# A change to a kernel

A Trainium2 kernel in raw Bass. Each change is traced through the code before it is run; then its result is given, and at the end why.

## The inputs

From the reference program:

~~~python
kernel_name = 'mk_cond_seq_d1_seqx_r4_af4df1'
~~~

The reference program's inputs, by name, type and shape:

~~~text
x: float32 [16, 256, 256]
cond_1024: float32 [16, 256]
L0_cond_ln_g: float32 [256]
L0_cond_ln_b: float32 [256]
L0_cond_Wg: float32 [256, 256]
L0_cond_bg: float32 [256]
L0_cond_Wb: float32 [256, 256]
L0_cond_bb: float32 [256]
L0_cond_Wqkv: float32 [768, 256]
L0_cond_bqkv: float32 [768]
L0_cond_Wp: float32 [256, 256]
L0_cond_bp: float32 [256]
L0_cond_W1: float32 [1024, 256]
L0_cond_b1: float32 [1024]
L0_cond_W2: float32 [256, 1024]
L0_cond_b2: float32 [256]
~~~

## The kernel

This version passes the check below. Parts that the changes do not touch are left out, as marked.

~~~python
from contextlib import ExitStack
import concourse.bass as bass
from concourse import mybir
F32 = mybir.dt.float32
F32R = mybir.dt.float32r
F16 = mybir.dt.float16
BF16 = mybir.dt.bfloat16
ALU = mybir.AluOpType
ACT = mybir.ActivationFunctionType
AX = mybir.AxisListType
P = 128
B, N, D, H = 16, 256, 256, 16
HD = D // H
KT = D // P
TT = N // P
HH = H // 2
EPS = 1e-5
MAX_ROW = P - 2
PART_ROW = (0, 4, 1, 5)
VC = 2 * HD
LAG = 3
PR = 8
# ... lines 23 to 29 stand in the diff
S_OT1, S_OT0 = 5, 13
def cond_block(nc, x, condT, vectors, WgT, WbT, WqkvT, WpT, bp, out):
    with ExitStack() as ctx:
        def sb(name, shape, dt=F32):
            return ctx.enter_context(nc.sbuf_tensor(name, shape, dt))
        def pb(name):
            return ctx.enter_context(nc.psum_tensor(name, [P, 512], F32))
        def sem(name):
            return ctx.enter_context(nc.semaphore(name))
        wqkv = sb("wqkv", [P, KT, 3 * D])
        wqkv_h = sb("wqkv_h", [P, KT, 3 * D], F32R)
        wqkv_l = sb("wqkv_l", [P, KT, 3 * D], F32R)
        wp = sb("wp", [P, KT, D])
        wp_h = sb("wp_h", [P, KT, D], F32R)
        wp_l = sb("wp_l", [P, KT, D], F32R)
        wg = sb("wg", [P, KT, D])
        wb = sb("wb", [P, KT, D])
        cond = sb("cond", [P, KT, B])
        vrows = sb("vrows", [7 * KT, P])
        vecs = sb("vecs", [P, 7, KT])
        row = sb("row", [1, D])
        bias_cols = sb("bias_cols", [P, KT, P])
        bias_b = sb("bias_b", [P, D])
# ... lines 53 to 60 stand in the diff
        gb_hl = sb("gb_hl", [P, 2 * D], F32R)
        pick = sb("pick", [P, B])
        pick_b = sb("pick_b", [P, P], F32R)
        xa = sb("xa", [P, NX, TT, D])
        stats = sb("stats", [P, TT, 6])
        mv = sb("mv", [P, TT, 2])
        pause = sb("pause", [P, 1])
        vare = sb("vare", [P, 2, TT])
# ... lines 69 to 76 stand in the diff
        qk_h = sb("qk_h", [P, 2, 2, 2, N], F32R)
        qk_l = sb("qk_l", [P, 2, 2, 2, N], F32R)
        qst = sb("qst", [P, 2, H, N], F32R)
        kst = sb("kst", [P, 2, H, N], F32R)
        v_st = sb("v_st", [P, 2, TT, H, VC])
# ... lines 82 to 94 left out
        h1b = sb("h1b", [P, TT, D])
        y = sb("y", [P, 2, TT, D])
        st_ps = [pb("st0"), pb("st1")]
# ... lines 98 to 126 stand in the diff
        gbl_ready = sem("gbl_ready")
        gb_zero = sem("gb_zero")
# ... lines 129 to 132 left out
        bias_done = sem("bias_done")
        bias_ready = sem("bias_ready")
        consts_ready = sem("consts_ready")
        v_step = sem("v_step")
        rstd_ready = sem("rstd_ready")
        xn_ready = sem("xn_ready")
        xdb_ready = sem("xdb_ready")
        xnT_done = sem("xnT_done")
# ... lines 141 to 147 stand in the diff
        kh_ready = sem("kh_ready")
        ql_ready = sem("ql_ready")
        kl_ready = sem("kl_ready")
# ... lines 151 to 172 left out
        def wait(eng, s, value):
            if value > 0:
                eng.wait_ge(s, value)
        def raw(ap):
            return ap.bitcast(F32)
        def has(a):
            return 0 <= a < B
        def first(a):
            return a == 0
        def half(a):
            return a // 2
        def par(a):
# ... lines 185 to 191 stand in the diff
        out_t = out.rearrange("b (p t) d -> b p t d", p=P)
# ... lines 193 to 229 stand in the diff
                    sp.wait_ge(gbl_ready, 1)
                    sp.wait_ge(gb_zero, 1)
                    sp.dma_start(raw(gb_hl[B:2 * B, :]), raw(gb_l[:])).then_inc(gbl_in, 16)
# ... lines 233 to 238 stand in the diff
        @block.gpsimd
        def _(pool):
            pool.memset(ident[:], 0.0).then_inc(ident_zero, 1)
# ... lines 242 to 244 left out
            def maxima(a, g):
# ... lines 246 to 249 left out
                for r, m in ((0, m_h), (1, m_l)):
                    pool.dma_start(raw(qst[MAX_ROW + r:MAX_ROW + 1 + r, p, g * HH:(g + 1) * HH, :])
                                 .rearrange("a h (t n) -> a (h t) n", t=TT),
                                 raw(m[:, g, :])).then_inc(max_in[g][p], 16)
            def norm_x(a):
                wait(pool, rstd_ready, 1 * a + 1)
                wait(pool, xnT_done, 1 * a)
# ... lines 257 to 272 left out
            def step(b):
                for h in range(H):
                    if h == 4:
                        one, two = has(b + 3), has(b - 2)
                        if one:
                            wait(pool, v_step, 3 * (b + 3) + 3)
                            wait(pool, xn_ready, 1 * (b + 3))
                        if two:
                            wait(pool, ln2_step, 4 * (b - 2) + 3)
                            wait(pool, y_ready, 1 * (b - 2))
                        which = slice(0 if one else 1, 2 if two else 1)
                        pool.tensor_tensor(rstd[:, which], vare[:, which], minus_half[:, which],
                                           ALU.pow).then_inc(rstd_ready, 1)
                    if h == 2 and has(b - 2):
                        wait(pool, gb_done, 1 * (b - 3) + 1)
                        pool.tensor_copy(pick_b[:], pick[:, b - 2:b - 1].broadcast_to([P, P])).then_inc(pick_b_ready, 1)
                    if h == 3:
                        maxima(b, 1)
                    if h == 10:
                        maxima(b + 1, 0)
                    if h == 6 and has(b - 2):
                        wait(pool, gb_ready, 1 * (b - 2) + 1)
                        wait(pool, h1_ready, 1 * (b - 2) + 1)
                        wait(pool, y_ready, 1 * (b - 3) + 1)
# ... lines 297 to 315 stand in the diff
        def _(act):
            def high_h(a):
                if not has(a):
                    return
                wait(act, hT_ready, 1 * a + 1)
                wait(act, v_done, 1 * (a - 2) + 1)
                nc.scalar.activation(hT_h[:, par(a)], hT[:], ACT.Copy).then_inc(hTh_ready, 1)
            def high_max(a, g, ps):
                wait(act, mT_done, 2 * a + g + 1)
                wait(act, max_in[g][1 - par(a)], 32 * half(a - 1) + 32)
                nc.scalar.activation(m_h[:, g, :], ps[0:HH * TT, 0:P], ACT.Copy, scale=-1.0).then_inc(mh_ready, 1)
            def high_q(a):
                if not has(a):
                    return
                wait(act, q_done, 1 * a + 1)
                wait(act, stack_in[1][par(a)], 16 * NSTK * half(a))
                wait(act, stack_in[0][par(a)], 16 * NSTK * half(a))
                for g in range(KT):
                    o = nc.scalar.activation(qk_h[:, par(a), 0, g, :], m0[:, g * N:(g + 1) * N],
                                             ACT.Identity, bias=vecs[:, 4, g:g + 1])
                o.then_inc(qh_ready, 1)
            def high_k(a):
                if not has(a):
                    return
                wait(act, k_done, 1 * a + 1)
                for g in range(KT):
                    o = nc.scalar.activation(qk_h[:, par(a), 1, g, :], m1[:, g * N:(g + 1) * N],
                                             ACT.Identity, bias=vecs[:, 5, g:g + 1])
                o.then_inc(kh_ready, 1)
# ... lines 345 to 350 left out
            def step(b):
                for h in range(H):
# ... lines 353 to 356 left out
                    if h == S_GB + 1 and has(b - 2):
                        wait(act, gb_done, 1 * (b - 2) + 1)
                        wait(act, y_ready, 1 * (b - 3) + 1)
                        nc.scalar.activation(gb[:], pv_ps[0][:], ACT.Copy).then_inc(gb_ready, 1)
# ... lines 361 to 368 left out
                    if h == S_AT + 1 and has(b - 1):
                        wait(act, attT_done, 1 * (b - 1) + 1)
                        wait(act, proj_done, 1 * (b - 2) + 1)
                        nc.scalar.activation(aT_h[:].rearrange("p k n -> p (k n)"), pv_ps[1][:],
                                             ACT.Copy).then_inc(aTh_ready, 1)
                    if h == S_VH and has(b + 1):
# ... lines 375 to 377 left out
                        nc.scalar.activation(v_st[:, par(a), :, :, 0:HD],
                                             m0[:].rearrange("p (t h d) -> p t h d", t=TT, h=H),
                                             ACT.Copy).then_inc(v_ready, 1)
# ... lines 381 to 396 stand in the diff
                        wait(act, st_done, i + 1)
# ... lines 398 to 413 stand in the diff
            def maximum(a, h):
                if not has(a):
                    return
                wait(dve, sa_done, 16 * a + h + 1)
                wait(dve, mT_done, 2 * (a - 2) + h // HH + 1)
# ... lines 419 to 423 left out
            def low_max(a, g):
                if not has(a):
                    return
                wait(dve, mh_ready, 2 * a + g + 1)
                dve.scalar_tensor_tensor(out=m_l[:, g, :], in0=(m1, pv_ps[0])[g][0:HH * TT, 0:P], scalar=-1.0,
                                         in1=m_h[:, g, :], op0=ALU.mult, op1=ALU.subtract).then_inc(ml_ready, 1)
            def normalise(a, g, stage):
# ... lines 431 to 433 left out
                if stage == 0:
                    wait(dve, o_done, 2 * a + g + 1)
                    dve.reciprocal(rec[:, g], sums[:, :, :, HD:HD + 1]).then_inc(rec_ready, 1)
                if stage == 1:
                    wait(dve, rec_ready, 2 * a + g + 1)
                    wait(dve, attT_done, 1 * (a - 1) + 1)
                    dve.tensor_tensor(att[:, :, g * P:(g + 1) * P].rearrange("p t (h d) -> p t h d", h=HH),
                                      sums[:, :, :, 0:HD], rec[:, g].broadcast_to([P, TT, HH, HD]),
                                      ALU.mult).then_inc(att_ready, 1)
            def low_qk(a, t, ps, hi_ready, lo_ready):
                if not has(a):
                    return
                wait(dve, hi_ready, 1 * a + 1)
                if t == 0:
                    wait(dve, stack_in[1][par(a)], 16 * NSTK * half(a))
                    wait(dve, stack_in[0][par(a)], 16 * NSTK * half(a))
                for g in range(KT):
                    o = dve.scalar_tensor_tensor(out=qk_l[:, par(a), t, g, :], in0=ps[:, g * N:(g + 1) * N],
                                                 scalar=vecs[:, 4 + t, g:g + 1], in1=qk_h[:, par(a), t, g, :],
                                                 op0=ALU.add, op1=ALU.subtract)
                o.then_inc(lo_ready, 1)
            def norm1(a, stage):
# ... lines 456 to 462 stand in the diff
                if stage == 1:
                    wait(dve, v_step, 3 * a + 1)
                    dve.memset(pause[:], 0.0)
                    for t in range(TT):
                        o = dve.bn_aggr(mv[:, t, :], stats[:, t, :])
                    o.then_inc(v_step, 1)
                if stage == 2:
                    wait(dve, v_step, 3 * a + 2)
                    dve.tensor_scalar(vare[:, 0], mv[:, :, 1], EPS, None, ALU.add).then_inc(v_step, 1)
                if stage == 3:
                    wait(dve, rstd_ready, 1 * a + 1)
                    wait(dve, xnT_done, 1 * a)
                    for t in range(TT):
# ... lines 476 to 485 stand in the diff
                wait(dve, aTh_ready, 1 * a + 1)
                dve.tensor_tensor(aT_l[:].rearrange("p k n -> p (k n)"), pv_ps[1][:],
                                  aT_h[:].rearrange("p k n -> p (k n)"), ALU.subtract).then_inc(aTl_ready, 1)
            def residual(a, stage):
                if not has(a):
                    return
                if stage == 0:
# ... lines 493 to 495 left out
                    dve.tensor_tensor(h1[:].rearrange("p t n -> p (t n)"), m1[:],
                                      xbuf(a).rearrange("p t n -> p (t n)"), ALU.add).then_inc(h1_ready, 1)
# ... lines 498 to 508 left out
                if stage == 3:
                    wait(dve, ln2_step, 4 * a + 2)
                    dve.tensor_scalar(vare[:, 1], mv2[:, :, 1], EPS, None, ALU.add).then_inc(ln2_step, 1)
                if stage == 4:
                    wait(dve, y_out[par(a)], 16 * half(a))
# ... lines 514 to 518 left out
                if stage == 5:
                    wait(dve, ln2_step, 4 * a + 4)
                    wait(dve, rstd_ready, 1 * a + 6)
                    wait(dve, h1b_ready, 1 * a + 1)
                    for t in range(TT):
                        o = dve.scalar_tensor_tensor(out=y[:, par(a), t, :], in0=y[:, par(a), t, :],
                                                     scalar=rstd[:, 1, t:t + 1], in1=h1b[:, t, :],
# ... lines 526 to 544 stand in the diff
                    (1, 0): [lambda: residual(b - 2, 1)],
                    (2, 0): [lambda: residual(b - 2, 2)],
                    (2, 1): [lambda: low_max(b, 1)],
                    (3, 0): [lambda: residual(b - 2, 3), lambda: norm1(b + 3, 0)],
                    (3, 1): [lambda: norm1(b + 3, 1)],
                    (4, 1): [lambda: norm1(b + 3, 2)],
                    (5, 1): [lambda: low_qk(b + 2, 0, m0, qh_ready, ql_ready)],
                    (6, 0): [lambda: normalise(b - 1, 1, 0)],
                    (6, 1): [lambda: low_qk(b + 2, 1, m1, kh_ready, kl_ready)],
# ... lines 554 to 569 stand in the diff
                    maximum(b + 1, h)
                    for part in between.get((h, 1), []):
                        part()
            dve.memset(ones[:], 1.0).then_inc(consts_ready, 1)
            dve.memset(minus_half[:], -0.5).then_inc(consts_ready, 1)
# ... lines 575 to 602 stand in the diff
            def mm(o, l, r, start, stop):
                return nc.tensor.matmul(o, l, r, start=start, stop=stop)
            def parts(o, l_h, l_l, r_h, r_l, k):
                for n, (l, r) in enumerate(((l_h, r_h), (l_l, r_h), (l_h, r_l))):
                    last = mm(o, l, r, k == 0 and n == 0, k == KT - 1 and n == 2)
                return last
            def project_qk(a, t, ps, done, quarter):
                p, g, k = par(a), quarter // KT, quarter % KT
                c = t * D + g * P
                o = parts(ps[:, g * N:(g + 1) * N], wqkv_h[:, k, c:c + P], wqkv_l[:, k, c:c + P],
                          hT_h[:, p, k, :], hT_l[:, p, k, :], k)
                if quarter == 3:
                    o.then_inc(done, 1)
# ... lines 616 to 622 left out
            def project_out(quarter):
                t, k = quarter // KT, quarter % KT
                o = parts(m1[:, t * D:(t + 1) * D], aT_h[:, k, t * P:(t + 1) * P],
                          aT_l[:, k, t * P:(t + 1) * P], wp_h[:, k, :], wp_l[:, k, :], k)
                if quarter == 3:
                    o.then_inc(proj_done, 1)
            def scores_max(a, h):
# ... lines 630 to 637 stand in the diff
                for t in range(TT):
                    o = mm(sa_ps[h % 2][:, t * N:(t + 1) * N], qst[0:MAX_ROW, p, h, t * P:(t + 1) * P],
                           kst[0:MAX_ROW, p, h, :], True, True)
                o.then_inc(sa_done, 1)
# ... lines 642 to 648 stand in the diff
                for t in range(TT):
                    o = mm(st_ps[h % 2][:, t * N:(t + 1) * N], kst[:, p, h, t * P:(t + 1) * P],
                           qst[:, p, h, :], True, True)
                o.then_inc(st_done, 1)
            def weigh(b, q):
                p, g, c = par(b), q // 2, q % 2 * N
                wait(pe, exp_done, 16 * b + 4 * q + 4)
# ... lines 656 to 662 stand in the diff
                    wait(pe, ml_ready, 2 * b + 2)
                    wait(pe, gb_ready, 1 * (b - 2) + 1)
                if q == 2:
                    wait(pe, aTl_ready, 1 * b)
                for k in range(TT):
                    for j in range(4):
                        h = 4 * q + j
                        o = mm(pv_ps[g][32 * j:32 * j + VC, c:c + N], v_st[:, p, k, h, :],
                               p32[:, h % PR, k * N:(k + 1) * N], k == 0, k == TT - 1)
# ... lines 672 to 681 left out
            def warm_up(n):
                for _ in range(n):
                    mm(sa_ps[1][:], zeros[:, 0:P], zeros[:], True, True)
            def transpose_max(a, g, ps):
                if not has(a):
# ... lines 687 to 704 stand in the diff
                        scores(b, h)
                    scores_max(b + 1, h)
                    a, j = (b, h - LAG) if h >= LAG else (b - 1, h - LAG + H)
# ... lines 708 to 710 left out
                        out_by_token(b - 1, 1)
                    if h == S_OT0:
                        out_by_token(b, 0)
                    if h == S_MT1 and has(b):
                        wait(pe, att_ready, 2 * (b - 1) + 1)
                        transpose_max(b, 1, pv_ps[0])
                    if h == S_GB and has(b - 2):
                        if first(b - 2):
                            pe.wait_ge(gbl_in, 16)
                        wait(pe, pick_b_ready, 1 * (b - 2) + 1)
                        wait(pe, ml_ready, 2 * min(b, B - 1) + 2)
                        wait(pe, att_ready, 2 * min(b - 1, B - 1) + 1)
                        mm(pv_ps[0][:], pick_b[:], gb_hl[:], True, True).then_inc(gb_done, 1)
                    for quarter in [n for n in range(4) if Q_SLOTS[n] == h and has(b + 2) and not first(b + 1)]:
                        if quarter == 0:
                            wait(pe, hTl_ready, 1 * (b + 2) + 1)
                        project_qk(b + 2, 0, m0, q_done, quarter)
                    for quarter in [n for n in range(4) if K_SLOTS[n] == h and has(b + 2) and not first(b + 1)]:
                        if quarter == 0:
                            wait(pe, h1_ready, 1 * (b - 2) + 1)
                            wait(pe, kl_ready, 1 * (b + 1) + 1)
                        project_qk(b + 2, 1, m1, k_done, quarter)
                    if h == S_MT0 and has(b + 1):
                        wait(pe, h1_ready, 1 * (b - 2) + 1)
                        wait(pe, kl_ready, (1 * (b + 2) + 1) if has(b + 2) else B)
                        transpose_max(b + 1, 0, m1)
                    for quarter in [n for n in range(4) if V_SLOTS[n] == h and has(b + 1)]:
                        if quarter == 0:
                            wait(pe, ql_ready, (1 * (b + 2) + 1) if has(b + 2) else B)
# ... lines 740 to 748 left out
                    for quarter in [n for n in range(4) if P_SLOTS[n] == h and has(b - 1)]:
                        if quarter == 0 and first(b - 1):
                            pe.wait_ge(wpl_ready, 1)
                        if quarter == 0:
                            wait(pe, aTl_ready, 1 * (b - 1) + 1)
                            wait(pe, h1_ready, 1 * (b - 2) + 1)
                            wait(pe, kl_ready, (1 * (b + 2) + 1) if has(b + 2) else B)
# ... lines 756 to 779 stand in the diff
                for m in range(KT):
                    for k in range(KT):
# ... lines 782 to 792 stand in the diff
    import numpy as np
    from concourse.bass_utils import run_bass_kernel_spmd
# ... lines 795 to 818 left out
~~~

## The check

Each version is built for the chip and then run in the instruction-level simulator with its race detector on. The run must end, and the outputs must be finite and agree with the reference within bounds. A version can fail by a data race, a semaphore race, a deadlock, NaN or inf, wrong values, a read of memory that it has not written, or a refusal by the build. The simulator fills memory that was never written with NaN and refuses most reads of bytes that still belong to an earlier tile. The race detector takes semaphore waits and drains, with what follows from them, as order. Queue order serves between TensorE's matmuls and transposes, except in the row-tile case below; on another engine it does not order a compute instruction's write after an earlier compute instruction's read, whatever the distance. It also counts as data races, when nothing orders them, two engines on one PSUM bank and 32-partition quadrant, reads included; two matmuls from different row tiles of one tiling mode into one bank and quadrant; and two Pool instructions in which different Q7 cores both read or both write the same 16 partitions, the cores being counted from each operand's start partition. A wait on an engine's compute instruction covers its earlier compute instructions. Most reads of SBUF or PSUM bytes last written under another tensor's name are refused, padding included.

## Change 1, to the kernel above

~~~diff
--- before.py
+++ after.py
@@ -23,7 +23,8 @@
 Q_SLOTS, K_SLOTS, V_SLOTS, P_SLOTS = (0, 1, 3, 4), (1, 3, 4, 5), (7, 7, 8, 9), (11, 12, 13, 15)
 S_MT1, S_GB, S_AT, S_MT0, S_XT = 1, 3, 8, 8, 11
 S_QH, S_KH, S_VH = 5, 6, 10
-WARM = 14
+WARM = (9, 5)
+PIECE = 2
 NSTK = 8
 NX = 6
 S_O1, S_O0 = 3, 11
@@ -53,8 +54,7 @@
         ones = sb("ones", [P, N])
         ident = sb("ident", [P, P])
         zeros = sb("zeros", [P, 512], BF16)
-        gT = sb("gT", [P, KT, B])
-        bT = sb("bT", [P, KT, B])
+        gb_part = sb("gb_part", [P, KT, B])
         gfull = sb("gfull", [P, KT, B])
         bfull = sb("bfull", [P, KT, B])
         gb_l = sb("gb_l", [B, 2 * D], F32R)
@@ -69,8 +69,6 @@
         rstd = sb("rstd", [P, 2, TT])
         minus_half = sb("minus_half", [P, 2, TT])
         xn = sb("xn", [P, TT, D])
-        gcol = sb("gcol", [P, KT])
-        bcol = sb("bcol", [P, KT])
         hT = sb("hT", [P, KT, N])
         hT_h = sb("hT_h", [P, 2, KT, N], F32R)
         hT_l = sb("hT_l", [P, 2, KT, N], F32R)
@@ -98,29 +96,34 @@
         sa_ps = [pb("sa0"), pb("sa1")]
         pv_ps = [pb("pv0"), pb("pv1")]
         m0, m1 = pb("m0"), pb("m1")
-        small_in = sem("small_in")
-        wqkv_in = sem("wqkv_in")
+        cond_in = sem("cond_in")
+        row_in = sem("row_in")
+        wqk_in = sem("wqk_in")
+        wv_in = sem("wv_in")
         wp_in = sem("wp_in")
-        x_in = [sem("x_in0"), sem("x_in1")]
+        x_in = [sem(f"x_in{i}") for i in range(4)]
         stack_in = [[sem(f"stack_in{g}{p}") for p in range(2)] for g in range(2)]
         max_in = [[sem(f"max_in{g}{p}") for p in range(2)] for g in range(2)]
-        ones_in = sem("ones_in")
-        pad_zero = sem("pad_zero")
+        qpad_ready = sem("qpad_ready")
+        kpad_ready = sem("kpad_ready")
         y_out = [sem("y_out0"), sem("y_out1")]
         gbl_in = sem("gbl_in")
         ident_zero = sem("ident_zero")
         ident_ready = sem("ident_ready")
         zeros_ready = sem("zeros_ready")
         mx_zero = sem("mx_zero")
-        wqkvh_ready = sem("wqkvh_ready")
+        wqkh_ready = sem("wqkh_ready")
+        wvh_ready = sem("wvh_ready")
         wph_ready = sem("wph_ready")
-        wqkvl_ready = sem("wqkvl_ready")
+        wqkl_ready = sem("wqkl_ready")
+        wvl_ready = sem("wvl_ready")
+        v_ones_ready = sem("v_ones_ready")
         wpl_ready = sem("wpl_ready")
         vecT_done = sem("vecT_done")
         vecs_ready = sem("vecs_ready")
         bias_cols_ready = sem("bias_cols_ready")
         gammaT_done = sem("gammaT_done")
-        gT_ready = sem("gT_ready")
+        gbpart_ready = sem("gbpart_ready")
         gfull_ready = sem("gfull_ready")
         gbrow_done = sem("gbrow_done")
         gbh_ready = sem("gbh_ready")
@@ -141,7 +144,6 @@
         hT_ready = sem("hT_ready")
         hTh_ready = sem("hTh_ready")
         hTl_ready = sem("hTl_ready")
-        gcol_ready = sem("gcol_ready")
         q_done = sem("q_done")
         k_done = sem("k_done")
         qh_ready = sem("qh_ready")
@@ -185,7 +187,7 @@
             return a % 2
         def xbuf(a):
             return xa[:, a % NX]
-        def steps(body, first=-2, last=B + 1):
+        def steps(body, first=-1, last=B + 1):
             for b in range(first, last):
                 body(b)
         x_t = x.rearrange("b (p t) d -> b p t d", p=P)
@@ -193,37 +195,41 @@
         block = ctx.enter_context(nc.Block())
         @block.sync
         def _(sp):
+            wqkv_t = WqkvT.rearrange("(k p) n -> p k n", p=P)
             sp.dma_start(xbuf(0), x_t[0]).then_inc(x_in[0], 16)
-            for dst, src in [
-                (vrows[:], vectors),
-                (cond[:], condT.rearrange("(k p) n -> p k n", p=P)),
-                (wg[:], WgT.rearrange("(k p) n -> p k n", p=P)),
-                (wb[:], WbT.rearrange("(k p) n -> p k n", p=P)),
-                (row[:], bp.rearrange("(a n) -> a n", a=1)),
-            ]:
-                sp.dma_start(dst, src).then_inc(small_in, 16)
-            sp.dma_start(wqkv[:], WqkvT.rearrange("(k p) n -> p k n", p=P)).then_inc(wqkv_in, 16)
+            sp.dma_start(vrows[:], vectors).then_inc(cond_in, 16)
+            sp.dma_start(cond[:], condT.rearrange("(k p) n -> p k n", p=P)).then_inc(cond_in, 16)
+            sp.dma_start(wqkv[:, :, 0:2 * D], wqkv_t[:, :, 0:2 * D]).then_inc(wqk_in, 16)
             sp.dma_start(xbuf(1), x_t[1]).then_inc(x_in[1], 16)
             sp.dma_start(wp[:], WpT.rearrange("(k p) n -> p k n", p=P)).then_inc(wp_in, 16)
-            sp.wait_ge(consts_ready, 2)
-            sp.wait_ge(pad_zero, 4)
-            sp.dma_start(raw(kst[MAX_ROW:P]).rearrange("r p h n -> r (p h n)"), ones[:, 0:P]).then_inc(ones_in, 16)
+            sp.dma_start(row[:], bp.rearrange("(a n) -> a n", a=1)).then_inc(row_in, 16)
+            sp.dma_start(wqkv[:, :, 2 * D:3 * D], wqkv_t[:, :, 2 * D:3 * D]).then_inc(wv_in, 16)
+            sp.dma_start(xbuf(2), x_t[2]).then_inc(x_in[2], 16)
+            sp.dma_start(xbuf(3), x_t[3]).then_inc(x_in[3], 16)
             def stack(a, g, t):
                 if not has(a):
                     return
                 wait(sp, st_done, 16 * (a - 2) + HH * (g + 1))
-                wait(sp, (ql_ready, kl_ready)[t], 1 * a + 1)
+                if a < 2 and t == 0:
+                    sp.wait_ge(qpad_ready, 2 * a + g + 1)
+                if a < 2 and t == 1:
+                    sp.wait_ge(kpad_ready, a + 1)
                 s, p = stack_in[g][par(a)], par(a)
                 dst, hi, lo = (qst, kst)[t], qk_h[:, p, t, g, :], qk_l[:, p, t, g, :]
-                for r, src in zip(PART_ROW, (hi, lo, hi, lo) if t == 0 else (hi, hi, lo, lo)):
-                    sp.dma_start(raw(dst[r:P:P // HD, p, g * HH:(g + 1) * HH, :]), raw(src)).then_inc(s, 16)
+                wait(sp, (qh_ready, kh_ready)[t], 1 * a + 1)
+                for n in (0, 2) if t == 0 else (0, 1):
+                    sp.dma_start(raw(dst[PART_ROW[n]:P:P // HD, p, g * HH:(g + 1) * HH, :]), raw(hi)).then_inc(s, 16)
+                wait(sp, (ql_ready, kl_ready)[t], 1 * a + 1)
+                for n in (1, 3) if t == 0 else (2, 3):
+                    sp.dma_start(raw(dst[PART_ROW[n]:P:P // HD, p, g * HH:(g + 1) * HH, :]), raw(lo)).then_inc(s, 16)
             def step(b):
-                stack(b + 1, 1, 0)
-                stack(b + 1, 1, 1)
-                if has(b + 4):
+                if not first(b + 1):
+                    stack(b + 1, 1, 0)
+                    stack(b + 1, 1, 1)
+                if has(b + 4) and has(b):
                     wait(sp, xn_ready, 1 * (b + 2) + 1)
                     wait(sp, h1_ready, 1 * (b - 2) + 1)
-                    sp.dma_start(xbuf(b + 4), x_t[b + 4]).then_inc(x_in[par(b + 4)], 16)
+                    sp.dma_start(xbuf(b + 4), x_t[b + 4]).then_inc(x_in[(b + 4) % 4], 16)
                 stack(b + 2, 0, 0)
                 stack(b + 2, 0, 1)
                 if first(b + 1):
@@ -233,6 +239,8 @@
                 if has(b - 2):
                     wait(sp, y_ready, 1 * (b - 2) + 1)
                     sp.dma_start(out_t[b - 2], y[:, par(b - 2)]).then_inc(y_out[par(b - 2)], 16)
+            stack(0, 0, 0)
+            stack(0, 1, 0)
             steps(step, last=B + 2)
             for p in range(2):
                 sp.wait_ge(y_out[p], 16 * (B // 2))
@@ -297,19 +305,36 @@
                         pool.tensor_tensor(h1b[:], h1[:],
                                            gb[:, D:2 * D].rearrange("p (a n) -> p a n", a=1)
                                            .broadcast_to([P, TT, D]), ALU.add).then_inc(h1b_ready, 1)
-                    if h == 7 and has(b + 3) and not first(b + 3):
+                    if h == 7 and has(b + 3):
                         norm_x(b + 3)
                     if h == 9 and has(b - 1):
                         add_bias(b - 1)
                     if h == 13:
                         low_h(b + 3)
+            def ones_k(p, first_h, last_h):
+                for h in range(first_h, last_h, PIECE):
+                    o = pool.memset(raw(kst[:, p, h:h + PIECE, :]).rearrange("p h n -> p (h n)"), 1.0)
+                return o
+            def rstd_x(a):
+                pool.wait_ge(v_step, 3 * a + 3)
+                pool.tensor_tensor(rstd[:, 0], vare[:, 0], minus_half[:, 0], ALU.pow).then_inc(rstd_ready, 1)
+            ones_k(0, 0, 6)
+            rstd_x(0)
+            pool.wait_ge(xn_ready, 1)
+            ones_k(0, 6, H).then_inc(kpad_ready, 1)
             pool.memset(mx[:].rearrange("p a g c -> p (a g c)"), 0.0).then_inc(mx_zero, 1)
             pool.memset(raw(gb_hl[:]), 0.0).then_inc(gb_zero, 1)
             pool.wait_ge(ident_ready, 1)
             pool.tensor_tensor(pick[:], ident[:, 0:B], ident[:, B:2 * B], ALU.add).then_inc(pick_ready, 1)
-            pool.memset(raw(kst[:, 0]), 0.0).then_inc(pad_zero, 1)
-            step(-3)
-            pool.memset(raw(kst[:, 1]), 0.0).then_inc(pad_zero, 1)
+            ones_k(1, 0, 6)
+            rstd_x(1)
+            ones_k(1, 6, H).then_inc(kpad_ready, 1)
+            pool.memset(v_st[:, :, :, :, HD:VC].rearrange("p a t h d -> p (a t h) d"), D ** 0.5).then_inc(v_ones_ready, 1)
+            pool.wait_ge(wvh_ready, 1)
+            pool.tensor_tensor(wqkv_l[:, :, 2 * D:3 * D], wqkv[:, :, 2 * D:3 * D], wqkv_h[:, :, 2 * D:3 * D],
+                               ALU.subtract).then_inc(wvl_ready, 1)
+            pool.wait_ge(wph_ready, 1)
+            pool.tensor_tensor(wp_l[:], wp[:], wp_h[:], ALU.subtract).then_inc(wpl_ready, 1)
             pool.wait_ge(pick_ready, 1)
             steps(step, last=B + 2)
         @block.scalar
@@ -381,16 +406,14 @@
                     if h == S_XT + 1 and has(b + 3):
                         a = b + 3
                         wait(act, xnT_done, 1 * a + 1)
-                        wait(act, gcol_ready, 1 * a + 1)
                         wait(act, hTl_ready, 1 * a)
                         for k in range(KT):
                             o = nc.scalar.activation(hT[:, k, :], m0[:, k * N:(k + 1) * N], ACT.Identity,
-                                                     bias=bcol[:, k:k + 1], scale=gcol[:, k:k + 1])
+                                                     bias=bfull[:, k, a:a + 1], scale=gfull[:, k, a:a + 1])
                         o.then_inc(hT_ready, 1)
                     if h == S_XT + 2:
                         high_h(b + 3)
-                    if h == 15 and first(b + 2):
-                        high_q(1)
+                    if h == 4 and first(b + 1):
                         high_k(1)
                     if has(b):
                         i = 16 * b + h
@@ -398,16 +421,46 @@
                         if h % 4 == 0:
                             wait(act, pv_done, 4 * b + h // 4 + 1 - PR // 4)
                         nc.scalar.activation(p32[:, h % PR, :], st_ps[h % 2][:], ACT.Exp).then_inc(exp_done, 1)
+            def clear_q(p, g):
+                nc.scalar.activation(qst[:, p, HH * g:HH * (g + 1), :].rearrange("p h n -> p (h n)"),
+                                     ones[:, 0:1].broadcast_to([P, HH * N]), ACT.Copy, scale=0.0).then_inc(qpad_ready, 1)
+            def high_h_direct(a):
+                wait(act, xnT_done, 1 * a + 1)
+                act.wait_ge(gfull_ready, 1)
+                for k in range(KT):
+                    o = nc.scalar.activation(hT_h[:, par(a), k, :], m0[:, k * N:(k + 1) * N], ACT.Identity,
+                                             bias=bfull[:, k, a:a + 1], scale=gfull[:, k, a:a + 1])
+                o.then_inc(hTh_ready, 1)
+            def stack_k0(g):
+                for lo, ready in ((0, kh_ready), (1, kl_ready)):
+                    act.wait_ge(ready, 1)
+                    for r in PART_ROW[2 * lo:2 * lo + 2]:
+                        act.dma_start(raw(kst[r:P:P // HD, 0, g * HH:(g + 1) * HH, :]),
+                                      raw((qk_h, qk_l)[lo][:, 0, 1, g, :])).then_inc(stack_in[g][0], 16)
+            for dst, src in ((wg, WgT), (wb, WbT)):
+                act.dma_start(dst[:], src.rearrange("(k p) n -> p k n", p=P)).then_inc(cond_in, 16)
             act.wait_ge(consts_ready, 1)
-            for p in range(2):
-                nc.scalar.activation(qst[:, p].rearrange("p h n -> p (h n)"),
-                                     ones[:, 0:1].broadcast_to([P, H * N]), ACT.Copy, scale=0.0).then_inc(pad_zero, 1)
-            act.wait_ge(wqkv_in, 16)
-            nc.scalar.activation(wqkv_h[:], wqkv[:], ACT.Copy).then_inc(wqkvh_ready, 1)
-            step(-3)
+            clear_q(0, 0)
+            clear_q(0, 1)
+            act.wait_ge(wqk_in, 16)
+            nc.scalar.activation(wqkv_h[:, :, 0:2 * D], wqkv[:, :, 0:2 * D], ACT.Copy).then_inc(wqkh_ready, 1)
+            high_h_direct(0)
+            clear_q(1, 0)
+            act.wait_ge(vecs_ready, 1)
+            high_q(0)
+            high_k(0)
+            act.wait_ge(kpad_ready, 1)
+            stack_k0(0)
+            high_h_direct(1)
+            stack_k0(1)
+            act.wait_ge(wv_in, 16)
+            nc.scalar.activation(wqkv_h[:, :, 2 * D:3 * D], wqkv[:, :, 2 * D:3 * D], ACT.Copy).then_inc(wvh_ready, 1)
+            high_q(1)
+            clear_q(1, 1)
             act.wait_ge(wp_in, 16)
             nc.scalar.activation(wp_h[:], wp[:], ACT.Copy).then_inc(wph_ready, 1)
-            act.wait_ge(vecs_ready, 1)
+            act.wait_ge(bias_done, 1)
+            nc.scalar.activation(bias_b[:], st_ps[1][:, 0:D], ACT.Copy).then_inc(bias_ready, 1)
             steps(step, last=B + 2)
         @block.vector
         def _(dve):
@@ -456,7 +509,7 @@
                 if not has(a):
                     return
                 if stage == 0:
-                    wait(dve, x_in[par(a)], 16 * (half(a) + 1))
+                    wait(dve, x_in[a % 4], 16 * (a // 4 + 1))
                     for t in range(TT):
                         o = dve.bn_stats(stats[:, t, :], xbuf(a)[:, t, :])
                     o.then_inc(v_step, 1)
@@ -476,10 +529,16 @@
                         o = dve.tensor_scalar(xn[:, t, :], xbuf(a)[:, t, :], mv[:, t, 0:1], rstd[:, 0, t:t + 1],
                                               ALU.subtract, ALU.mult)
                     o.then_inc(xn_ready, 1)
-                if stage == 4:
-                    wait(dve, hT_ready, 1 * a)
-                    dve.tensor_copy(gcol[:], gfull[:, :, a])
-                    dve.tensor_copy(bcol[:], bfull[:, :, a]).then_inc(gcol_ready, 1)
+            def h_direct(a):
+                wait(dve, xnT_done, 1 * a + 1)
+                for k in range(KT):
+                    o = dve.tensor_scalar(hT[:, k, :], m0[:, k * N:(k + 1) * N], gfull[:, k, a:a + 1],
+                                          bfull[:, k, a:a + 1], ALU.mult, ALU.add)
+                o.then_inc(hT_ready, 1)
+            def low_h_direct(a):
+                wait(dve, hTh_ready, 1 * a + 1)
+                wait(dve, hT_ready, 1 * a + 1)
+                dve.tensor_tensor(hT_l[:, par(a)], hT[:], hT_h[:, par(a)], ALU.subtract).then_inc(hTl_ready, 1)
             def low_att(a):
                 if not has(a):
                     return
@@ -526,19 +585,11 @@
                                                      op0=ALU.mult, op1=ALU.add)
                     o.then_inc(y_ready, 1)
             def set_up_rows():
-                dve.wait_ge(vecs_ready, 1)
-                for k in range(KT):
-                    o = dve.tensor_scalar(bias_cols[:, k, :], ones[:, 0:P], vecs[:, 6, k:k + 1], D ** -0.5, ALU.mult, ALU.mult)
-                o.then_inc(bias_cols_ready, 1)
                 dve.wait_ge(gbrow_done, 1)
                 dve.wait_ge(gb_zero, 1)
                 dve.tensor_copy(gb_hl[0:B, :], st_ps[0][0:B, :]).then_inc(gbh_ready, 1)
                 dve.wait_ge(gbh_ready, 1)
                 dve.tensor_tensor(gb_l[:], st_ps[0][0:B, :], gb_hl[0:B, :], ALU.subtract).then_inc(gbl_ready, 1)
-                dve.wait_ge(wph_ready, 1)
-                dve.tensor_tensor(wp_l[:], wp[:], wp_h[:], ALU.subtract).then_inc(wpl_ready, 1)
-                dve.wait_ge(bias_done, 1)
-                dve.tensor_copy(bias_b[:], st_ps[1][:, 0:D]).then_inc(bias_ready, 1)
             def step(b):
                 between = {
                     (0, 0): [lambda: residual(b - 2, 0)],
@@ -554,16 +605,16 @@
                     (7, 0): [lambda: normalise(b - 1, 1, 1)],
                     (8, 1): [lambda: residual(b - 2, 4)],
                     (9, 1): [lambda: low_max(b + 1, 0), lambda: low_att(b - 1)],
-                    (10, 1): [lambda: residual(b - 2, 5), lambda: norm1(b + 3, 4)],
+                    (10, 1): [lambda: residual(b - 2, 5)],
                     (14, 0): [lambda: normalise(b, 0, 0)],
                     (14, 1): [lambda: normalise(b, 0, 1)],
                 }
-                if first(b + 2):
-                    between[(12, 1)] = [set_up_rows]
-                    between[(15, 0)] = [lambda: low_qk(1, 0, m0, qh_ready, ql_ready)]
-                    between[(15, 1)] = [lambda: low_qk(1, 1, m1, kh_ready, kl_ready)]
                 if first(b + 1):
-                    del between[(5, 1)], between[(6, 1)]
+                    for slot in ((3, 0), (3, 1), (4, 1), (5, 1), (6, 1), (9, 1)):
+                        del between[slot]
+                    between[(1, 0)] = [lambda: low_qk(1, 0, m0, qh_ready, ql_ready)]
+                    between[(5, 0)] = [lambda: low_qk(1, 1, m1, kh_ready, kl_ready)]
+                    between[(9, 0)] = [lambda: low_max(0, 0)]
                 for h in range(H):
                     for part in between.get((h, 0), []):
                         part()
@@ -575,28 +626,41 @@
             dve.memset(zeros[:], 0.0).then_inc(zeros_ready, 1)
             for stage in range(3):
                 norm1(0, stage)
-            dve.memset(v_st[:, :, :, :, HD:VC].rearrange("p a t h d -> p (a t h) d"), D ** 0.5).then_inc(consts_ready, 1)
-            dve.wait_ge(small_in, 16 * 5)
             norm1(0, 3)
             dve.wait_ge(vecT_done, 1)
             dve.tensor_copy(vecs[:].rearrange("p v k -> p (v k)"), pv_ps[0][:, 0:7 * KT]).then_inc(vecs_ready, 1)
             dve.wait_ge(gammaT_done, 1)
             dve.wait_ge(vecs_ready, 1)
+            for c, dst in ((1, gb_part), (0, gfull)):
+                for k in range(KT):
+                    o = dve.tensor_scalar(dst[:, k, :], pv_ps[1][:, 16 * k:16 * k + B], vecs[:, 2, k:k + 1],
+                                          vecs[:, c, k:k + 1], ALU.add, ALU.mult)
+                if c:
+                    o.then_inc(gbpart_ready, 1)
+            dve.wait_ge(gbpart_ready, 1)
             for k in range(KT):
-                dve.tensor_scalar(gT[:, k, :], pv_ps[1][:, 16 * k:16 * k + B], vecs[:, 2, k:k + 1], None, ALU.add)
-                o = dve.tensor_scalar(bT[:, k, :], pv_ps[1][:, 32 + 16 * k:32 + 16 * k + B], vecs[:, 3, k:k + 1],
-                                      None, ALU.add)
-            o.then_inc(gT_ready, 1)
-            dve.wait_ge(gT_ready, 1)
-            for k in range(KT):
-                dve.tensor_scalar(gfull[:, k, :], gT[:, k, :], vecs[:, 0, k:k + 1], None, ALU.mult)
-                o = dve.scalar_tensor_tensor(out=bfull[:, k, :], in0=gT[:, k, :], scalar=vecs[:, 1, k:k + 1],
-                                             in1=bT[:, k, :], op0=ALU.mult, op1=ALU.add)
+                o = dve.scalar_tensor_tensor(out=bfull[:, k, :], in0=pv_ps[1][:, 32 + 16 * k:32 + 16 * k + B],
+                                             scalar=vecs[:, 3, k:k + 1], in1=gb_part[:, k, :], op0=ALU.add, op1=ALU.add)
             o.then_inc(gfull_ready, 1)
             dve.wait_ge(gfull_ready, 1)
-            norm1(0, 4)
-            dve.wait_ge(wqkvh_ready, 1)
-            dve.tensor_tensor(wqkv_l[:], wqkv[:], wqkv_h[:], ALU.subtract).then_inc(wqkvl_ready, 1)
+            h_direct(0)
+            low_h_direct(0)
+            dve.wait_ge(wqkh_ready, 1)
+            dve.tensor_tensor(wqkv_l[:, :, 0:2 * D], wqkv[:, :, 0:2 * D], wqkv_h[:, :, 0:2 * D],
+                              ALU.subtract).then_inc(wqkl_ready, 1)
+            for stage in range(3):
+                norm1(1, stage)
+            low_qk(0, 0, m0, qh_ready, ql_ready)
+            norm1(1, 3)
+            low_qk(0, 1, m1, kh_ready, kl_ready)
+            for k in range(KT):
+                o = dve.tensor_scalar(bias_cols[:, k, :], ones[:, 0:P], vecs[:, 6, k:k + 1], D ** -0.5, ALU.mult, ALU.mult)
+            o.then_inc(bias_cols_ready, 1)
+            h_direct(1)
+            low_h_direct(1)
+            set_up_rows()
+            for stage in range(3):
+                norm1(2, stage)
             steps(step, last=B + 2)
         @block.tensor
         def _(pe):
@@ -630,8 +694,6 @@
                 if not has(a):
                     return
                 p = par(a)
-                if first(a) and h == 0:
-                    pe.wait_ge(ones_in, 16)
                 if h % HH == 0:
                     wait(pe, stack_in[h // HH][p], 16 * NSTK * (half(a) + 1))
                 wait(pe, max_done, 16 * a + h - 1)
@@ -642,7 +704,7 @@
             def scores(b, h):
                 p = par(b)
                 if first(b) and h < 2:
-                    pe.wait_ge(bias_ready, 1)
+                    pe.wait_ge((gbl_ready, bias_ready)[h], 1)
                 if h % HH == 0:
                     wait(pe, max_in[h // HH][p], 32 * (half(b) + 1))
                 wait(pe, exp_done, 16 * b + h - 1)
@@ -656,7 +718,7 @@
                 if q == 0:
                     wait(pe, v_ready, 1 * b + 1)
                 if q == 0 and first(b):
-                    pe.wait_ge(consts_ready, 3)
+                    pe.wait_ge(v_ones_ready, 1)
                 if q % 2 == 0:
                     wait(pe, att_ready, 2 * b + g - 1)
                 if q == 0:
@@ -687,18 +749,43 @@
                     return
                 wait(pe, max_done, 16 * a + HH * (g + 1))
                 nc.tensor.transpose(ps[:, 0:P], mx[:, par(a), g, :], ident[:]).then_inc(mT_done, 1)
-            def set_up_rows():
+            def rows_gb():
                 pe.wait_ge(gfull_ready, 1)
                 for i, w in enumerate((gfull, bfull)):
                     for k in range(KT):
                         o = nc.tensor.transpose(st_ps[0][0:B, (2 * i + k) * P:(2 * i + k + 1) * P], w[:, k, :],
                                                 ident[:])
                 o.then_inc(gbrow_done, 1)
+            def rows_bias():
                 pe.wait_ge(wp_in, 16)
+                pe.wait_ge(row_in, 16)
                 pe.wait_ge(bias_cols_ready, 1)
                 for k in range(KT):
                     mm(st_ps[1][:, 0:D], bias_cols[:, k, :], wp[:, k, :], k == 0, False)
                 mm(st_ps[1][:, 0:D], ones[0:1, 0:P], row[:], False, True).then_inc(bias_done, 1)
+            def turn_x(a):
+                wait(pe, xn_ready, 1 * a + 1)
+                for t in range(TT):
+                    for k in range(KT):
+                        o = nc.tensor.transpose(m0[:, k * N + t * P:k * N + (t + 1) * P],
+                                                xn[:, t, k * P:(k + 1) * P], ident[:])
+                o.then_inc(xnT_done, 1)
+            def project_first():
+                for t, ps in ((0, m0), (1, m1)):
+                    for l, r in ((wqkv_h, hT_h), (wqkv_h, hT_l)):
+                        for g in range(KT):
+                            c = t * D + g * P
+                            for k in range(KT):
+                                mm(ps[:, g * N:(g + 1) * N], l[:, k, c:c + P], r[:, 0, k, :],
+                                   r is hT_h and k == 0, False)
+                pe.wait_ge(wqkl_ready, 1)
+                for t, ps, done in ((0, m0, q_done), (1, m1, k_done)):
+                    for g in range(KT):
+                        c = t * D + g * P
+                        for k in range(KT):
+                            o = mm(ps[:, g * N:(g + 1) * N], wqkv_l[:, k, c:c + P], hT_h[:, 0, k, :],
+                                   False, k == KT - 1)
+                    o.then_inc(done, 1)
             def step(b):
                 for h in range(H):
                     if has(b):
@@ -756,24 +843,15 @@
                             wait(pe, ml_ready, 2 * min(b + 1, B - 1) + 1)
                         project_out(quarter)
                     if h == S_XT and has(b + 3):
-                        wait(pe, xn_ready, 1 * (b + 3) + 1)
                         wait(pe, v_ready, 1 * (b + 1) + 1)
-                        if first(b + 2):
-                            pe.wait_ge(ql_ready, 1)
-                        for t in range(TT):
-                            for k in range(KT):
-                                o = nc.tensor.transpose(m0[:, k * N + t * P:k * N + (t + 1) * P],
-                                                        xn[:, t, k * P:(k + 1) * P], ident[:])
-                        o.then_inc(xnT_done, 1)
-                    if h == S_XT and first(b + 2):
-                        set_up_rows()
-                        wait(pe, hTl_ready, 2)
-                        wait(pe, kl_ready, 1)
-                        for quarter in range(4):
-                            project_qk(1, 0, m0, q_done, quarter)
-                        for quarter in range(4):
-                            project_qk(1, 1, m1, k_done, quarter)
-            pe.wait_ge(small_in, 16 * 5)
+                        turn_x(b + 3)
+                    if h < 4 and first(b + 1):
+                        if h == 0:
+                            pe.wait_ge(kl_ready, 1)
+                        project_qk(1, 1, m1, k_done, h)
+            pe.wait_ge(zeros_ready, 1)
+            warm_up(WARM[0])
+            pe.wait_ge(cond_in, 16 * 4)
             pe.wait_ge(ident_ready, 1)
             nc.tensor.transpose(pv_ps[0][:, 0:7 * KT], vrows[:], ident[0:7 * KT, 0:7 * KT]).then_inc(vecT_done, 1)
             for w, c in ((wg, 0), (wb, 32)):
@@ -782,11 +860,19 @@
                         o = mm(pv_ps[1][:, c + 16 * m:c + 16 * m + B], w[:, k, m * P:(m + 1) * P], cond[:, k, :],
                                k == 0, k == KT - 1)
             o.then_inc(gammaT_done, 1)
-            step(-3)
-            pe.wait_ge(zeros_ready, 1)
-            warm_up(WARM)
-            pe.wait_ge(wqkvl_ready, 1)
-            pe.wait_ge(consts_ready, 2)
+            turn_x(0)
+            warm_up(WARM[1])
+            pe.wait_ge(wqkh_ready, 1)
+            pe.wait_ge(hTl_ready, 1)
+            project_first()
+            rows_gb()
+            pe.wait_ge(ql_ready, 1)
+            turn_x(1)
+            rows_bias()
+            pe.wait_ge(hTl_ready, 2)
+            for quarter in range(4):
+                project_qk(1, 0, m0, q_done, quarter)
+            pe.wait_ge(wvl_ready, 1)
             steps(step, last=B + 2)
 def kernel(**inputs):
     import concourse.bacc as bacc
~~~

### Trace

1. The diff, in order.
 - Constants: WARM becomes (9, 5), PIECE = 2.
 - Buffers: gT, bT, gcol and bcol go; gb_part comes.
 - Semaphores: the input semaphores are split (cond_in, row_in, wqk_in, wv_in, four x_in); qpad_ready and kpad_ready replace pad_zero and ones_in; the weight semaphores are split; v_ones_ready and gbpart_ready come; gcol_ready goes.
 - SP: new load order; `stack` waits on pads and splits hi from lo; steps start at b = -1.
 - Pool: fills kst with 1.0, runs rstd_x(0) and rstd_x(1), sets the v_st pad, computes the low parts of the V and output weights.
 - ACT: clear_q, high_h_direct from m0 to hT_h, stack_k0, bias_b copy; hT uses bfull and gfull.
 - DVE: h_direct from m0 to hT, low_h_direct, new gfull/bfull arithmetic, norm1 of 0, 1 and 2 in the prologue.
 - PE: project_first into m0 and m1, turn_x, rows_gb into st_ps[0], rows_bias into st_ps[1], and new waits.

2. Input counts. cond_in gets two SP DMAs (vrows, cond) and two ACT DMAs (wg, wb), 64 in all. PE waits `cond_in, 16 * 4`, the full sum, so no partial meeting of the wait is possible. x_in[a % 4] for a = 0..3 gets 16 each; a = 4 raises x_in[0] to 32, and the wait is 16 * (4 // 4 + 1) = 32; a = 15 waits x_in[3] >= 64, its fourth load. The counts close.

3. Pads. kst now holds 1.0 in every row that the stack DMAs leave alone. PART_ROW with step 8 covers rows congruent to 0, 4, 1 and 5 mod 8. Rows congruent to 2, 3, 6 and 7 stay. Does a 1.0 there add to a score? qst is cleared by clear_q, so 1.0 * 0 = 0; rows 126 and 127 are meant to be 1.0, against the negated maximum. clear_q raises qpad_ready to 1, 2, 3, 4 for (0,0), (0,1), (1,0), (1,1), matching `2 * a + g + 1`. kpad_ready is 1 after half 0 and 2 after half 1; SP uses a + 1 and ACT waits 1 before stack_k0(0). This closes.

4. stack_in for a = 0. SP issues stack(0,0,0) and stack(0,1,0), four DMAs per g; ACT's stack_k0(g) issues four per g. That is 8 * 16 = 128, what scores_max waits for. SP skips stack(0,1,*) by `if not first(b + 1)`, and stack(b + 2, 0, *) begins at a = 1. Nothing is doubled. The a = 2 increments wait for `st_done` 8, which follows PE's wait on 128.

5. Prologue statistics. Does norm1(1, 1) overwrite mv while norm1(0, 3) reads it? h_direct(0) has waited xnT_done 1, which follows xn_ready 1. Does rstd_x(1) overwrite rstd early? Pool waits `xn_ready, 1` first. norm1(2, *) follows h_direct(1)'s wait for xnT_done 2. These close.

6. First use of m0: turn_x(0) transposes into m0 and raises xnT_done to 1. ACT then runs:
 `wait(act, xnT_done, 1 * a + 1)`, `act.wait_ge(gfull_ready, 1)`, and two activations reading `m0[:, k * N:(k + 1) * N]`, then hTh_ready.
 DVE runs: `dve.wait_ge(gfull_ready, 1)`, then in h_direct(0) `wait(dve, xnT_done, 1 * a + 1)` and two tensor_scalar reads of the same m0 columns, then hT_ready.
 m0 is one [P, 512] F32 tensor, so 2 KiB per partition, one bank, and both engines read all 128 partitions. Is one ordered behind the other? ACT never waits hT_ready in high_h_direct. DVE waits hTh_ready only in low_h_direct(0), after its own m0 reads were issued. ACT's waits on wqk_in and gfull_ready come before its reads; gfull_ready is raised before h_direct(0), so it does not cover DVE's reads. The order is missing both ways.

7. Could read against read be harmless? The check counts two engines on one bank and quadrant as a race, reads included. The Trainium skill's PSUM page likewise says that ScalarE and VectorE reading the same bank and quadrant raise a collision and return wrong data. Elsewhere the code orders such pairs: low_qk waits hi_ready before reading ps, low_att waits aTh_ready, low_max waits mh_ready. h_direct has no such wait.

8. The same for a = 1. high_h_direct(1) waits xnT_done 2 and gfull_ready; h_direct(1) waits xnT_done 2. ACT's `stack_k0(0)` before it waits kl_ready 1, which orders it after DVE's low_qk(0, 1), not after h_direct(1). A second unordered pair on m0.

9. Reuse of hT: h_direct(1) writes hT after low_h_direct(0) read it on DVE. PE waited `hTl_ready, 1` before turn_x(1), and h_direct(1) waits its xnT_done 2, so this closes. turn_x(1) over m0 waits ql_ready 1, which follows both reads of the Q product.

10. project_first. For m0 the order is hT_h: g = 0 with k = 0 (start) and k = 1, then g = 1 with k = 0 (start) and k = 1; then hT_l for g = 0 and g = 1 with start False; then wqkv_l. Both g ranges lie in one bank: columns 0:256 and 256:512. Per the PSUM page, a start matmul clears the written bits of the whole 2 KiB bank. The start for g = 1 therefore clears the bits of columns 0:256 while the g = 0 group is still open. The first hT_l matmul for g = 0 then overwrites instead of adding, and the hT_h * wqkv_h product is lost there. The old project_qk finished g = 0 before opening g = 1. So the Q and K products of batch 0, heads 0 to 7, hold only small correction terms. On a chip that gives finite wrong values, the same in m1.

11. Remaining spots. PE waits zeros_ready before warm_up. rows_bias waits row_in, wp_in and bias_cols_ready. scores(0, 0) waits gbl_ready before reusing st_ps[0], and scores(0, 1) waits bias_ready before st_ps[1]. The prologue waits seem acyclic: ACT's kl_ready wait needs DVE's norm1(1, 3), which needs Pool's rstd_x(1) and PE's turn_x(0), none behind ACT's stack_k0.

12. Two faults stand. The unordered ACT and DVE reads of bank m0 (steps 6 and 8) are met first, before project_first can start, since PE waits hTl_ready 1. No semaphore orders them on any schedule. The wrong Q and K of step 10 would show only in the compared output. The forecast is a data race on PSUM bank m0 between high_h_direct(0) and h_direct(0).

Verdict before the run: it fails with a data race (chance of passing: 3 in 100).

### Result

The version failed with a data race.

~~~text
PsumBankConflict: PSUM bank conflict (core 0): DVE READ(m0) and the earlier Activation READ(m0) both use PSUM bank 6, partitions 0-31, and nothing orders them: the earlier instruction is Activation instruction #7 and engine DVE is only synchronized with Activation instructions through #0.
Prior Instruction I-1002 : ACT Activation out=[dt.float32r@hT_h_set+256:[[1024, 128], [1, 256]]] in=[dt.float32@m0_set+256:[[512, 128], [1, 256]], dt.float32@bfull_set+16:[[32, 128], [1, 1]], dt.float32@gfull_set+16:[[32, 128], [1, 1]], 0] func=ActivationFunctionType.Identity  update:S[hTh_ready]++1
Current Instruction I-2183 : DVE TensorScalarPtr wait:S[xnT_done]>=1 out=[dt.float32@hT_set:[[512, 128], [1, 256]]] in=[dt.float32@m0_set:[[512, 128], [1, 256]], dt.float32@gfull_set:[[32, 128], [1, 1]], dt.float32@bfull_set:[[32, 128], [1, 1]]] op0=AluOpType.mult reverse0=False op1=AluOpType.add reverse1=False apply_transpose=False is_tensor_scalar_addr=False is_scalar_tensor_tensor=False is_tensor_tensor_scan=False negate_second_output=False 
~~~

## Trying a fix

Step 6 found it: I-1002 is `high_h_direct(0)` at `k = 1`, I-2183 `h_direct(0)` at `k = 0`, both in bank 6, DVE holding only `xnT_done`. DVE must wait `hTh_ready`; step 8's pair shares that line. Step 10's second start is mended too.

~~~diff
--- before.py
+++ after.py
@@ -531,4 +531,5 @@
                     o.then_inc(xn_ready, 1)
             def h_direct(a):
+                wait(dve, hTh_ready, 1 * a + 1)
                 wait(dve, xnT_done, 1 * a + 1)
                 for k in range(KT):
@@ -778,5 +779,5 @@
                             for k in range(KT):
                                 mm(ps[:, g * N:(g + 1) * N], l[:, k, c:c + P], r[:, 0, k, :],
-                                   r is hT_h and k == 0, False)
+                                   r is hT_h and g == 0 and k == 0, False)
                 pe.wait_ge(wqkl_ready, 1)
                 for t, ps, done in ((0, m0, q_done), (1, m1, k_done)):
~~~

`hTh_ready` counts 1 and 2 for the two direct calls, and ACT's earlier waits need nothing after `h_direct(a)`, so no cycle appears. One start per bank leaves the columns of `g = 1` with clear bits, so their first product overwrites and the later ones add. That rests on the start clearing the whole bank. A further fault in the long prologue or behind left-out lines is the remaining risk. Chance of passing: 80 in 100.

The patched version stopped with an error in the simulator.

~~~text
RuntimeError: I-3862: start=False matmul into m0 outside an open accumulation group in that PSUM bank (none started, already stopped, or the data belongs to another group): missing start=True?
~~~

### A second try, on top of the first

The bank race no longer stops the run; the first patch's second line fell short. The message names m0 and a `start=False` matmul outside an open group. Leaving `g = 1` without a start does that: the stop of `g = 0` in the `wqkv_l` pass ends the bank's only group before `g = 1` gets its low terms. The message's I-3862 does not say which product it was. Each column half can get its own start and stop, with no other group opened in that bank between them. Putting `g` outermost supplies this: the `wqkv_h` products of one half go into m0 and m1, two banks, then the `wqkv_l` products close both before the next half starts.

~~~diff
--- before.py
+++ after.py
@@ -773,19 +773,20 @@
                 o.then_inc(xnT_done, 1)
             def project_first():
-                for t, ps in ((0, m0), (1, m1)):
-                    for l, r in ((wqkv_h, hT_h), (wqkv_h, hT_l)):
-                        for g in range(KT):
-                            c = t * D + g * P
+                for g in range(KT):
+                    for t, ps in ((0, m0), (1, m1)):
+                        c = t * D + g * P
+                        for r in (hT_h, hT_l):
                             for k in range(KT):
-                                mm(ps[:, g * N:(g + 1) * N], l[:, k, c:c + P], r[:, 0, k, :],
-                                   r is hT_h and g == 0 and k == 0, False)
-                pe.wait_ge(wqkl_ready, 1)
-                for t, ps, done in ((0, m0, q_done), (1, m1, k_done)):
-                    for g in range(KT):
+                                mm(ps[:, g * N:(g + 1) * N], wqkv_h[:, k, c:c + P], r[:, 0, k, :],
+                                   r is hT_h and k == 0, False)
+                    if g == 0:
+                        pe.wait_ge(wqkl_ready, 1)
+                    for t, ps, done in ((0, m0, q_done), (1, m1, k_done)):
                         c = t * D + g * P
                         for k in range(KT):
                             o = mm(ps[:, g * N:(g + 1) * N], wqkv_l[:, k, c:c + P], hT_h[:, 0, k, :],
                                    False, k == KT - 1)
-                    o.then_inc(done, 1)
+                        if g == KT - 1:
+                            o.then_inc(done, 1)
             def step(b):
                 for h in range(H):
~~~

Every group now opens with `start=True`, closes with `stop=True`, and is alone in its bank while open, as in `project_qk`. `q_done` and `k_done` still rise once, after the last product of `g = 1`. The `wqkl_ready` wait needs nothing from these matmuls, because DVE computes `wqkv_l` before `low_qk(0, 0)`, so no cycle arises. What remains is a later fault that the two earlier stops hid. Chance of passing: 85 in 100.

The patched version passed the check.

The pass confirms the `hTh_ready` order, which cures both read pairs; no chip run was made. No run tested the regrouping alone. The regrouping gives up the `g = 1` high products ahead of `wqkl_ready`, and the `hTh_ready` wait gives up DVE's read beside ACT's. "holding only `xnT_done`" fits the wait printed on I-2183 alone: DVE had also passed `gfull_ready`, which does not order ACT's read. A start of its own for `g = 1` is not needed on a chip: by the PSUM page a product over clear bits overwrites, so one start per bank would serve both halves. Against the first try, the regrouping therefore only satisfies the simulator; against change 1, it also removes the fault of step 10.

## Why change 1 failed

The check's statement gives the rule: two engines on one bank and quadrant conflict, reads included. In the printed lines before the change, ACT alone reads the transposed x in m0, and `high_h` reads `hT` in SBUF.

The Trainium skill's PSUM page reports ScalarE-read against VectorE-read there as `PSUM_COLLISION` with mostly wrong data, so overlapping reads would harm a chip run. The simulator also wants a `start=False` product inside an open group.

The trace in hindsight. The forecast was right, by the reported cause. Step 6 decided it, with step 7 supplying the rule for reads.

Step 4 is false in one place: "The a = 2 increments wait for `st_done` 8" holds for g = 0 only; for g = 1, `16 * (a - 2) + HH * (g + 1)` gives 16. The conclusion survives, since the PE passes its g = 1 wait at h = 8 of step -1, before `st_done` reaches 16.

Step 8's second pair, a = 1, is confirmed by the code and ordered by the same patched line; the message does not reach it.

Step 12 is false where it puts the reads of steps 6 and 8 together before `project_first`. Only the a = 0 pair comes before it; `turn_x(1)`, on which the a = 1 pair waits, follows `project_first()` in the PE's program. The forecast rests on the a = 0 pair and stands.

Step 10's second fault, the g = 1 start clearing g = 0's bits, follows from the PSUM page, but no run reached it: the race stopped the first, and the first try had already taken that start away. The patched version lacks it, since each bank's g = 0 group closes before g = 1 starts. Step 12's claim that it would show only in the compared output is false, since the simulator also wants no other group started in a bank and quadrant between a group's start and its stop, and the `g = 1` start of change 1 opens one there.

To carry over. When a change makes two of TensorE, ScalarE and VectorE access one PSUM bank and quadrant, look for semaphore waits, direct or through other engines, that order the accesses, even if they only read or use disjoint columns. When accumulation groups sharing a bank and quadrant are interleaved, check that a later group's start does not clear the bits of an open one and, for the simulator, that each product without a start lies in an open group.
